# A change to a kernel

A Trainium2 kernel in raw Bass. Each change is traced through the code before it is run; then its result is given, and at the end why.

## The inputs

The reference program's inputs, by name, type and shape:

~~~text
x: float32 [64, 32, 256]
ctx_768: float32 [64, 257, 192]
L0_xattn_Wq: float32 [256, 256]
L0_xattn_bq: float32 [256]
L0_xattn_Wk: float32 [192, 256]
L0_xattn_bk: float32 [256]
L0_xattn_Wv: float32 [192, 256]
L0_xattn_bv: float32 [256]
L0_xattn_Wo: float32 [256, 256]
L0_xattn_bo: float32 [256]
L0_attn_Wq: float32 [256, 256]
L0_attn_bq: float32 [256]
L0_attn_Wk: float32 [256, 256]
L0_attn_bk: float32 [256]
L0_attn_Wv: float32 [256, 256]
L0_attn_bv: float32 [256]
L0_attn_Wo: float32 [256, 256]
L0_attn_bo: float32 [256]
L0_ffn_w_shared_in: float32 [256, 512]
L0_ffn_w_shared_out: float32 [256, 256]
L0_ffn_w1_shared: float32 [256, 512]
L0_ffn_w2: float32 [8, 256, 256]
L0_ffn_w_gate: float32 [256, 8]
L0_ffn_gate_bias: float32 [8]
~~~

## The kernel

This version passes the check below. Parts that the changes do not touch are left out, as marked.

~~~python
import concourse.bass as bass
from concourse import mybir
from contextlib import ExitStack
f32 = mybir.dt.float32
f32r = mybir.dt.float32r
ALU = mybir.AluOpType
ACT = mybir.ActivationFunctionType
AX = mybir.AxisListType
B, T, D = 64, 32, 256
S, C = 257, 192
H, HD = 16, 16
P = 128
# ... lines 13 to 19 left out
KT = 2
# ... lines 21 to 27 left out
def perceiver_kernel(nc, x, ctx, xwq, xbq, xwk, xbk, xwv, xbv, xwo, xbo, awq, abq, awk, abk, awv, abv,
                     awo, abo, w_in, w_out, w1, w2, w_gate, gate_bias, out):
    stack = ExitStack()
    with stack:
        def sb(name, shape, dt=f32, on=stack):
            return on.enter_context(nc.sbuf_tensor(name, shape, dt))
        def sem(name, on=stack):
            return on.enter_context(nc.semaphore(name))
        pb = stack.enter_context(nc.psum_tensor("pb", [P, 8, 512], f32))
        ident = sb("ident", [P, P])
# ... lines 38 to 52 left out
        raw_in = sem("raw_in")
        ROWS = (slice(0, 64), slice(64, P))
        RAW_LOADS = 13
        def apart(eng):
            eng.nop(nofuse=True)
        cross = ExitStack()
        with cross:
            def sc(name, shape, dt=f32):
                return sb(name, shape, dt, cross)
# ... lines 62 to 70 left out
            CXl = [sc(f"CXl{k}", [P, 2, KT, P]) for k in range(2)]
            CXh = [sc(f"CXh{k}", [P, KT, 2, C - P]) for k in range(2)]
            ctx_in = [sem(f"ctx_in{k}", cross) for k in range(2)]
            ctx_v = ctx[:, 0:KT * P, :].rearrange("b (p t) c -> b p t c", t=KT)
            LOADS = 64
            def load_context(sp, n, k):
                for x in range(2):
                    src = ctx_v[n * 2 + x] if isinstance(n, int) else ctx_v[bass.ds(n * 2 + x, 1)].rearrange("a p t c -> p (a t) c")
                    sp.dma_start(CXl[k][:, x], src[:, :, 0:P]).then_inc(ctx_in[k], 16)
                    sp.dma_start(CXh[k][:, :, x], src[:, :, P:C]).then_inc(ctx_in[k], 16)
            pro = ExitStack()
            with pro:
# ... lines 83 to 103 left out
                x_in = [sem(f"x_in{b}", pro) for b in range(4)]
                wq_in, kv_in, bias_in, cl_in = (sem(n, pro) for n in ("wq_in", "kv_in", "bias_in", "cl_in"))
                consts, const_step = (sem(n, pro) for n in ("consts", "const_step"))
                stats, aggr, eps_added, rstd_ready, shift_step, xn_dve, xn_act, bq_scaled = (
                    sem(n, pro) for n in ("stats", "aggr", "eps_added", "rstd_ready", "shift_step", "xn_dve", "xn_act", "bq_scaled"))
                xt_done, xt_hi, xt_lo, q_done, q_hi, q_lo = (
                    sem(n, pro) for n in ("xt_done", "xt_hi", "xt_lo", "q_done", "q_hi", "q_lo"))
                wq_hi, wq_lo, kv_hi, kv_lo = (sem(n, pro) for n in ("wq_hi", "wq_lo", "kv_hi", "kv_lo"))
                cl_t, cl_hi, cl_lo, left_k, left_v, kl_hi, kl_lo = (
                    sem(n, pro) for n in ("cl_t", "cl_hi", "cl_lo", "left_k", "left_v", "kl_hi", "kl_lo"))
                x_v = x.rearrange("b t d -> (b t) d").rearrange("(n p) d -> p n d", p=P)
                with nc.Block() as block:
# ... lines 116 to 129 left out
                    def _(pool):
# ... lines 131 to 133 left out
                        nc.gpsimd.memset(ident[:], 0.0)
# ... lines 135 to 138 left out
                        nc.gpsimd.affine_select(out=ident[:], in_=ident[:], compare_op=ALU.not_equal, fill=1.0,
# ... lines 140 to 209 left out
                    def _(dve):
# ... lines 211 to 268 left out
                        last.then_inc(kl_lo, 1)
                        dve.wait_ge(consts, 1)
                        nc.vector.tensor_reduce(half_mask[:], head_mask[:].rearrange("p (r h) -> p h r", r=2), AX.X, ALU.add)
                        nc.vector.tensor_reduce(pair_mask[:], head_mask[:].rearrange("p (j e) -> p e j", e=2), AX.X, ALU.add)
                        nc.vector.tensor_reduce(stacked_id[:], ident[:].rearrange("p (b q) -> p q b", q=T), AX.X, ALU.add)
                        split_q(3)
                    @block.tensor
                    def _(pe):
                        def transpose_x(b):
                            pe.wait_ge(xn_dve, b + 1)
                            pe.wait_ge(xn_act, b + 1)
                            for c in range(DC):
                                if b >= 2:
                                    pe.wait_ge(xt_lo, 2 * (b - 2) + c + 1)
                                for t in range(4):
                                    last = nc.tensor.transpose(pb[:, 2 * (b % 2) + c, P * t:P * t + P],
                                                               xn[:, 4 * b + t, c * P:c * P + P], ident[:])
                                last.then_inc(xt_done, 1)
                        def project(b):
                            pe.wait_ge(xt_lo, 2 * b + 2)
                            for co in range(DC):
                                if b:
                                    pe.wait_ge(q_lo, 2 * b + co - 1)
                                cs = slice(co * P, co * P + P)
                                bs = slice(512 * b, 512 * b + 512)
                                for ci in range(DC):
                                    for m, (w, t) in enumerate(((WQh, xTh), (WQh, xTl), (WQl, xTh))):
                                        last = nc.tensor.matmul(pb[:, 4 + co, :], w[:, ci, cs], t[:, ci, bs],
                                                                start=(ci, m) == (0, 0), stop=(ci, m) == (1, 2))
                                last.then_inc(q_done, 1)
                        pe.wait_ge(consts, 1)
                        transpose_x(0)
                        transpose_x(1)
                        pe.wait_ge(wq_lo, 1)
                        project(0)
                        transpose_x(2)
                        pe.wait_ge(cl_in, 16)
                        nc.tensor.transpose(pb[:, 6, 0:B], ctxl[:, 0:P], ident[0:B, 0:B])
                        nc.tensor.transpose(pb[0:64, 6, B:2 * B], ctxl[:, P:C], ident[0:B, 0:B]).then_inc(cl_t, 1)
                        project(1)
                        transpose_x(3)
                        project(2)
                        pe.wait_ge(kv_lo, 1)
                        pe.wait_ge(cl_lo, 1)
                        def last_token(v, bank, off):
                            for c in range(DC):
                                cs = slice(c * P, c * P + P)
                                o = pb[:, bank, off + c * B:off + c * B + B]
                                nc.tensor.matmul(o, KVh[:, v, 0, cs], CL[:, 0, :], start=True, stop=False)
                                nc.tensor.matmul(o, KVh[:, v, 0, cs], CL[:, 1, :], start=False, stop=False)
                                nc.tensor.matmul(o, KVl[:, v, 0, cs], CL[:, 0, :], start=False, stop=False)
                                nc.tensor.matmul(o, KVh[0:64, v, 1, cs], CL[0:64, 2, :], start=False, stop=False)
                                nc.tensor.matmul(o, KVh[0:64, v, 1, cs], CL[0:64, 3, :], start=False, stop=False)
                                last = nc.tensor.matmul(o, KVl[0:64, v, 1, cs], CL[0:64, 2, :], start=False, stop=True)
                            return last
                        last_token(1, 6, 256).then_inc(left_v, 1)
                        last_token(0, 7, 0).then_inc(left_k, 1)
                        project(3)
            NP = B // 2
            TR = [sc(f"TR{k}", [P, 2, 3 * KT * P], f32r) for k in range(2)]
            KR = [sc(f"KR{k}", [P, DC, 2, 2, SP_], f32r) for k in range(2)]
            VR = [sc(f"VR{k}", [P, 2, KT, D]) for k in range(2)]
            QB = [sc(f"QB{k}", [P, 2, DC, HG, T], f32r) for k in range(2)]
            SC = [sc(f"SC{k}", [P, NHG, S]) for k in range(2)]
            PR = [sc(f"PR{k}", [P, NHG, S]) for k in range(2)]
            PTs = [sc(f"PTs{k}", [P, KT, NHG * P]) for k in range(2)]
            PL = sc("PL", [P, NHG, G])
            neg_max = [sc(f"neg_max{k}", [P, NHG]) for k in range(2)]
            sums = [sc(f"sums{k}", [P, NHG, 2]) for k in range(2)]
            recip = sc("recip", [P, NHG, G])
            RST, PST = sc("RST", [P, NHG * G, T]), sc("PST", [P, NHG * G, T])
            parts = [sc(f"part{k}", [P, DC * G, T]) for k in range(2)]
            recip_rows = sc("recip_rows", [P, DC * P])
            xwo_raw = OT[:, NT - DC:NT].rearrange("p t c n -> p t (c n)")
            def w2_raw(i):
                return OT[:, bass.ds(i, 1)].rearrange("p t c n -> p t (c n)")
# ... lines 345 to 354 stand in the diff
            LOW, HIGH = slice(0, 2 * KT * P), 2 * KT * P
            CHANNELS = ((LOW, psT), (slice(HIGH, HIGH + KT * P), psT[:, 0:KT * P]))
            def reach(eng, s, value):
                if not isinstance(value, int) or value > 0:
                    eng.wait_ge(s, value)
            def over_pairs(eng, step):
                for j in range(2):
                    step(0, j, j)
                with eng.Fori(1, NG - 1) as i:
                    for j in range(2):
                        step(i, j, i * 2 + j)
                for j in range(2):
                    step(NG - 1, j, (NG - 1) * 2 + j)
            def before(p, n):
                return not isinstance(p, int) or p < n
            def after(p, n):
                return not isinstance(p, int) or p > n
            with nc.Block() as block:
                @block.sync
                def _(sp):
                    sp.dma_start(xwo_raw, xwo.rearrange("(c p) n -> p c n", p=P)).then_inc(wo_in, 16)
                    sp.dma_start(xbo_rows[:], xbo.rearrange("(a n) -> a n", a=1).broadcast_to([P, D])).then_inc(wo_in, 16)
                    for k, w in enumerate((awq, awk, awv, awo)):
                        sp.dma_start(aw_raw[:, k], w.rearrange("(o p) n -> p o n", p=P)).then_inc(raw_in, 16)
                    for k, w in enumerate((w_in, w1)):
                        sp.dma_start(wi_raw[:, :, k, :], w.rearrange("(c p) n -> p c n", p=P)).then_inc(raw_in, 16)
                    for row in (0, 32):
                        sp.dma_start(abo_raw[row:row + 1, :], abo.rearrange("(a n) -> a n", a=1)).then_inc(raw_in, 16)
                    with nc.allow_non_contiguous_dma(reason="biases, one element per partition"):
                        for k, b in enumerate((xbv, abq, abk, abv)):
                            sp.dma_start(bcol[:, k, :], b.rearrange("(c p) -> p c", p=P)).then_inc(raw_in, 16)
                    sp.dma_start(gate_b[:], gate_bias.rearrange("(a n) -> a n", a=1).broadcast_to([P, E])).then_inc(raw_in, 16)
                    def step(i, j, p):
                        if before(p, NP - 2):
                            sp.wait_ge(t_done, p * 2 + 2)
                            load_context(sp, p + 2, j)
                        if j == 0:
                            reach(sp, w2_hi, i)
                            src = w2_v[i:i + 1] if isinstance(i, int) else w2_v[bass.ds(i, 1)]
                            sp.dma_start(w2_raw(i), src.rearrange("a p n -> p a n")).then_inc(w2_in, 16)
                    over_pairs(sp, step)
                @block.gpsimd
                def _(pool):
                    for k in range(2):
                        last_i = nc.gpsimd.memset(KR[k][:, :, :, :, S:SP_].bitcast(f32), 0.0)
                    last_i.then_inc(pads, 1)
                    def queries(b, k):
                        reach(pool, s_done, (b - 1) * 2)
                        for part, q in enumerate((QTh, QTl)):
                            src = q[:, :, bass.ds(b * T, T)].bitcast(f32).unsqueeze(2).broadcast_to([P, DC, HG, T])
                            msk = half_mask[:].unsqueeze(1).unsqueeze(3).broadcast_to([P, DC, HG, T])
                            last = nc.gpsimd.tensor_tensor(QB[k][:, part], src, msk, ALU.mult)
                        last.then_inc(q_ready, 1)
                    def last_keys(p, k):
                        reach(pool, s_done, (p - 1) * 4)
                        src = KL[:, bass.ds(p * 2, 2), :, :].bitcast(f32).rearrange("p x c h -> p c h x")
                        for c in range(DC):
                            last = nc.gpsimd.tensor_copy(KR[k][:, c, :, :, LAST:S].rearrange("p h x o -> p h (x o)"), src[:, c])
                        last.then_inc(key_ready, 1)
                    def last_probabilities(b, k, col):
                        pool.wait_ge(exp_done, (b + 1) * 4)
                        apart(pool)
                        nc.gpsimd.tensor_copy(PL[:, :, col], PR[k][:, :, LAST]).then_inc(pl_copied, 1)
                    def spread(i):
                        reach(pool, rt_done, i)
                        pool.wait_ge(recip_done, i * 2 + 2)
                        apart(pool)
                        sid = stacked_id[:].unsqueeze(1).broadcast_to([P, NHG * G, T])
                        nc.gpsimd.tensor_tensor(RST[:], sid, recip[:].rearrange("p g b -> p (g b)").unsqueeze(2).broadcast_to([P, NHG * G, T]),
                                                ALU.mult).then_inc(rst_ready, 1)
                        pool.wait_ge(pl_copied, i * 4 + 4)
                        nc.gpsimd.tensor_tensor(PST[:], sid, PL[:].rearrange("p g b -> p (g b)").unsqueeze(2).broadcast_to([P, NHG * G, T]),
                                                ALU.mult).then_inc(pst_ready, 1)
                    queries(0, 0)
                    last_keys(0, 0)
                    def step(i, j, p):
# ... lines 431 to 434 left out
                        if before(p, NP - 1):
# ... lines 436 to 439 left out
                        if j == 0:
                            reach(pool, pst_ready, i)
                        last_probabilities(a, 0, 2 if j else 0)
                        if j == 1:
                            pool.wait_ge(w2_in, i * 16 + 16)
                            apart(pool)
                            raw = w2_raw(i)
                            nc.gpsimd.tensor_copy(W2h[:, bass.ds(i, 1), :], raw).then_inc(w2_hi, 1)
                            pool.wait_ge(w2_hi, i + 1)
                            apart(pool)
                            nc.gpsimd.tensor_tensor(W2l[:, bass.ds(i, 1), :], raw, W2h[:, bass.ds(i, 1), :].bitcast(f32), ALU.subtract)
                            pool.wait_ge(wo_in, 32)
                            xt = X[:, bass.ds(i, 1), :]
                            nc.gpsimd.tensor_tensor(xt, xt, xbo_rows[:].unsqueeze(1), ALU.add)
                            if isinstance(i, int) and i == 0:
                                nc.gpsimd.tensor_copy(XWOh[:], xwo_raw).then_inc(wo_hi, 1)
                                pool.wait_ge(wo_hi, 1)
# ... lines 457 to 461 left out
                def _(act):
                    def context_hi(n, k, part):
                        cols, ps = CHANNELS[part]
                        act.wait_ge(t_done, n * 2 + part + 1)
                        nc.scalar.activation(TR[k][:, 0, cols], ps, ACT.Copy).then_inc(t_hi, 1)
                    def reciprocal_rows(i):
                        act.wait_ge(rt_done, i + 1)
                        reach(act, m_free, i)
                        nc.scalar.activation(recip_rows[:], psM[1], ACT.Copy).then_inc(m_copied, 1)
                    def keys_hi(n, k):
                        act.wait_ge(k_done, n + 1)
                        reach(act, s_done, (n - 1) * 4)
# ... lines 474 to 476 left out
                    def values(n, k):
                        act.wait_ge(v_done, n + 1)
                        reach(act, pv_done, (n - 1) * 2)
# ... lines 480 to 482 left out
                    def exponentials(b, k, n, par, gs):
                        for g in gs:
                            act.wait_ge(clipped, b * 4 + g + 1)
                            if g == 0:
                                reach(act, pt_done, b - 1)
                                reach(act, pl_copied, b - 1)
                            if g == 0 and k == 0:
                                reach(act, recip_done, n - 1)
                            nc.scalar.activation(PR[k][:, g, :], SC[k][:, g, :], ACT.Exp, bias=neg_max[k][:, g:g + 1], scale=-1.0,
                                                 accum_out=sums[par][:, g, k:k + 1]).then_inc(exp_done, 1)
                    def weights(b, k, kts):
                        reach(act, pv_done, b - 1)
# ... lines 495 to 502 left out
                    def step(i, j, p):
# ... lines 504 to 508 left out
                        if before(p, NP - 1):
# ... lines 510 to 513 left out
                        if before(p, NP - 2):
                            context_hi(p + 2, j, 0)
                        exponentials(a, 0, p, j, (1, 2, 3))
                        if before(p, NP - 2):
# ... lines 518 to 522 left out
                    exponentials(B - 1, 1, NP - 1, 1, (2, 3))
# ... lines 524 to 527 left out
                def _(dve):
                    def context_lo(n, k, part):
                        cols, ps = CHANNELS[part]
                        dve.wait_ge(t_hi, n * 2 + part + 1)
                        nc.vector.tensor_tensor(TR[k][:, 1, cols], ps, TR[k][:, 0, cols].bitcast(f32), ALU.subtract).then_inc(t_lo, 1)
                    def keys_lo(n, k, c):
                        dve.wait_ge(k_hi, n * 2 + c + 1)
                        nc.vector.scalar_tensor_tensor(KR[k][:, c, 1, :, 0:LAST], psK[c].rearrange("p (x n) -> p x n", x=2), bk[:, c:c + 1],
                                                       KR[k][:, c, 0, :, 0:LAST].bitcast(f32), ALU.add, ALU.subtract).then_inc(k_lo, 1)
                    def clip(b, k, c):
                        dve.wait_ge(s_done, b * 2 + c + 1)
                        reach(dve, exp_done, (b - 1) * 4)
                        for r in range(2):
                            g = 2 * c + r
                            nc.vector.tensor_scalar(SC[k][:, g, :], psS[r][:, 0:S], -CLAMP, CLAMP, ALU.max, ALU.min,
                                                    accum_out=neg_max[k][:, g:g + 1]).then_inc(clipped, 1)
                    def weights(b, k):
                        reach(dve, pv_done, b - 1)
                        dve.wait_ge(pt_done, b + 1)
                        nc.vector.tensor_copy(PTs[k][:, 1, :], psP[1]).then_inc(pt_dve, 1)
                    def reciprocals(n, k, i):
                        dve.wait_ge(exp_done, n * 8 + 8)
                        if k == 0:
                            reach(dve, rst_ready, i)
                        nc.vector.reciprocal(recip[:, :, 2 * k:2 * k + 2], sums[k][:]).then_inc(recip_done, 1)
                    def finish_first(i):
                        o = psO.rearrange("p (cb e q) -> p cb e q", e=2, q=T)
                        dve.wait_ge(rt_done, i + 1)
                        vl = VLT[:, :, bass.ds(i * G, G)].unsqueeze(3).broadcast_to([P, DC, G, T])
                        nc.vector.tensor_tensor(parts[0][:].rearrange("p (c b) q -> p c b q", c=DC),
                                                psM[0].rearrange("p (c b q) -> p c b q", c=DC, b=G), vl, ALU.mult).then_inc(fin_step, 1)
                        dve.wait_ge(fin_step, i * 3 + 1)
                        nc.vector.scalar_tensor_tensor(parts[1][:], o[:, :, 0, :], pair_mask[:, 0:1], parts[0][:],
                                                       ALU.mult, ALU.add).then_inc(fin_step, 1)
                    def finish_odd(i):
                        o = psO.rearrange("p (cb e q) -> p cb e q", e=2, q=T)
                        dve.wait_ge(fin_step, i * 3 + 2)
                        nc.vector.scalar_tensor_tensor(parts[0][:], o[:, :, 1, :], pair_mask[:, 1:2], parts[1][:],
                                                       ALU.mult, ALU.add).then_inc(fin_step, 1)
                    def finish_scale(i):
                        dve.wait_ge(fin_step, i * 3 + 3)
                        dve.wait_ge(m_copied, i + 1)
                        nc.vector.tensor_tensor(OT[:, bass.ds(i, 1), :, :].rearrange("p a c t -> p (a c t)"),
                                                parts[0][:].rearrange("p cb q -> p (cb q)"), recip_rows[:],
                                                ALU.mult).then_inc(m_free, 1)
                    context_lo(0, 0, 0)
                    context_lo(0, 0, 1)
                    context_lo(1, 1, 0)
                    for c in range(DC):
                        keys_lo(0, 0, c)
                    context_lo(1, 1, 1)
                    def step(i, j, p):
                        a = p * 2
                        clip(a, 0, 0)
                        if j == 1 and after(i, 0):
                            finish_odd(i - 1)
                        if after(p, 0):
                            weights(a - 2, 0)
                        clip(a, 0, 1)
                        if after(p, 0):
                            reciprocals(p - 1, 1 - j, i)
                        if before(p, NP - 1):
                            keys_lo(p + 1, 1 - j, 0)
                        if after(p, 0):
                            weights(a - 1, 1)
                        clip(a + 1, 1, 0)
                        if before(p, NP - 2):
                            context_lo(p + 2, j, 0)
                        if before(p, NP - 1):
                            keys_lo(p + 1, 1 - j, 1)
                        if j == 1 and after(i, 0):
                            finish_scale(i - 1)
                        clip(a + 1, 1, 1)
                        if before(p, NP - 2):
                            context_lo(p + 2, j, 1)
                        if j == 0 and after(i, 0):
                            finish_first(i - 1)
                    over_pairs(dve, step)
                    weights(B - 2, 0)
                    reciprocals(NP - 1, 1, NG)
                    weights(B - 1, 1)
                    finish_first(NG - 1)
                    finish_odd(NG - 1)
# ... lines 611 to 629 stand in the diff
                        if phase == 0:
                            pe.wait_ge(t_lo, n * 2 + 2)
                        else:
                            pe.wait_ge(k_crossed, n + 1)
                        for m, (w, t) in enumerate(PASSES):
                            for h in ((0, 1), (1, 0))[phase]:
                                c = h ^ phase
                                last = nc.tensor.matmul(psK[c], KV[w][ROWS[h], 0, 0, c * P:c * P + P], TR[k][ROWS[h], t, LOW],
                                                        start=(phase, m) == (0, 0), stop=False, skip_group_check=True)
                        for m, (w, t) in enumerate(PASSES):
                            for h in ((0, 1), (1, 0))[phase]:
                                c = h ^ phase
                                last = nc.tensor.matmul(psK[c][:, h * KT * P:h * KT * P + KT * P], KV[w][ROWS[h], 0, 1, c * P:c * P + P],
                                                        TR[k][ROWS[h], t, HIGH:HIGH + KT * P], start=False, stop=(phase, m) == (1, 2),
                                                        skip_group_check=True)
                        last.then_inc(k_done if phase else k_crossed, 1)
                    def value_low(k, kt, swapped):
                        for m, (w, t) in enumerate(PASSES):
                            for h in range(2):
                                x = h ^ swapped
                                o = (x * KT + kt) * P
                                last = nc.tensor.matmul(psP[x][:, D * kt:D * kt + D], TR[k][ROWS[h], t, o:o + P], KV[w][ROWS[h], 1, 0, :],
                                                        start=(swapped, kt, m) == (1, 0, 0), stop=(swapped, kt, m) == (0, KT - 1, 2),
                                                        skip_group_check=True)
                        return last
                    def value_high(k, kt):
                        for m, (w, t) in enumerate(PASSES):
                            for x in range(2):
                                o = HIGH + kt * P
                                nc.tensor.matmul(psP[x][:, D * kt:D * kt + D], TR[k][ROWS[x], t, o:o + P], KV[w][ROWS[x], 1, 1, :],
                                                 start=False, stop=False, skip_group_check=True)
                    def values(n, k, phase):
                        if phase == 0:
                            pe.wait_ge(t_lo, n * 2 + 2)
                            reach(pe, pt_act, (n - 1) * 2)
                            reach(pe, pt_dve, (n - 1) * 2)
                            value_low(k, 0, 1)
                            value_low(k, 1, 1).then_inc(v_crossed, 1)
                        else:
                            pe.wait_ge(v_crossed, n + 1)
                            for kt in range(KT):
                                value_high(k, kt)
                            value_low(k, 0, 0)
                            value_low(k, 1, 0).then_inc(v_done, 1)
                    def scores(b, x, n, k, c):
                        pe.wait_ge(k_lo, n * 2 + c + 1)
                        if c == 0:
                            pe.wait_ge(key_ready, n + 1)
                            pe.wait_ge(q_ready, b + 1)
                        reach(pe, clipped, (b * 2 + c) * 2)
                        for m, (qa, kb) in enumerate(PASSES):
                            for h in range(2):
                                q = QB[x][ROWS[h], qa, c, :, :].rearrange("p h q -> p (h q)")
                                last = nc.tensor.matmul(psS[h][:, 0:SP_], q, KR[k][ROWS[h], c, kb, x, :], start=m == 0, stop=m == 2)
                        last.then_inc(s_done, 1)
                    def transpose_weights(b, k, phase):
                        if phase == 0:
                            pe.wait_ge(exp_done, b * 4 + 4)
                        else:
                            pe.wait_ge(pt_crossed, b + 1)
                        apart(pe)
                        for g in range(NHG):
                            for h in ((0, 1), (1, 0))[phase]:
                                kt = h ^ phase
                                o = P * g + 64 * h
                                last = nc.tensor.transpose(psP[kt][:, o:o + 64], PR[k][ROWS[h], g, P * kt:P * kt + P], ident[ROWS[h], ROWS[h]])
                        last.then_inc(pt_done if phase else pt_crossed, 1)
                    def weigh(k, par, j):
                        for kt in range(KT):
                            for c in range(DC):
                                o = (c * G + j) * 64
                                for jj in range(4):
                                    r = slice(32 * jj, 32 * jj + 32)
                                    last = nc.tensor.matmul(psO[r, o:o + 64], VR[par][:, k, kt, c * P + 32 * jj:c * P + 32 * jj + 32],
                                                            PTs[k][:, kt, (c * 4 + jj) * 64:(c * 4 + jj) * 64 + 64],
                                                            start=(j, kt, c) == (0, 0, 0),
                                                            stop=(j, kt, c) == (G - 1, KT - 1, DC - 1), skip_group_check=True)
                        last.then_inc(pv_done, 1)
                    def finish(i, keys_out):
                        pe.wait_ge(rst_ready, i + 1)
                        pe.wait_ge(pst_ready, i + 1)
                        pe.wait_ge(k_lo, keys_out)
                        for m, rst in enumerate((PST, RST)):
                            for par in range(2):
                                o = psM[m][ROWS[par], :].rearrange("p (c n) -> p c n", c=DC)
                                rhs = rst[:].rearrange("p (c e b) q -> p e c (b q)", c=DC, e=2)[:, par]
# ... lines 716 to 729 stand in the diff
                        scores(a, 0, p, j, 0)
                        if j == 1 and after(i, 0):
                            pe.wait_ge(fin_step, i * 3 - 2)
                            pe.wait_ge(m_copied, i)
                        if more:
                            keys(p + 1, 1 - j, 0)
                        if after(p, 0):
                            pe.wait_ge(v_evac, p + 1)
                            transpose_weights(a - 2, 0, 0)
                        scores(a, 0, p, j, 1)
                        if after(p, 0):
                            transpose_weights(a - 2, 0, 1)
                        if more:
                            keys(p + 1, 1 - j, 1)
                        if after(p, 0):
                            pe.wait_ge(pt_act, p * 2 - 1)
                            pe.wait_ge(pt_dve, p * 2 - 1)
                            transpose_weights(a - 1, 1, 0)
                            if j == 1:
# ... lines 749 to 757 stand in the diff
                            weigh(1, 1 - j, 1 if j else 3)
                        if isinstance(p, int) and p == 0:
# ... lines 760 to 770 stand in the diff
                    pe.wait_ge(v_evac, NP)
                    transpose_weights(B - 2, 0, 0)
                    transpose_weights(B - 2, 0, 1)
                    pe.wait_ge(pt_act, NP * 2 - 1)
                    pe.wait_ge(pt_dve, NP * 2 - 1)
                    transpose_weights(B - 1, 1, 0)
                    weigh(0, 1, 2)
                    transpose_weights(B - 1, 1, 1)
                    pe.wait_ge(pt_act, NP * 2)
                    pe.wait_ge(pt_dve, NP * 2)
                    weigh(1, 1, 3)
                    finish(NG - 1, NP * 2)
        AWh, AWl = sb("AWh", [P, 4, DC, D], f32r), sb("AWl", [P, 4, DC, D], f32r)
        WIh, WIl = sb("WIh", [P, DC, 2, 2 * HID], f32r), sb("WIl", [P, DC, 2, 2 * HID], f32r)
        WSh, WSl = sb("WSh", [P, DC, D], f32r), sb("WSl", [P, DC, D], f32r)
        WGh, WGl = sb("WGh", [P, DC, E], f32r), sb("WGl", [P, DC, E], f32r)
        bias_rows = sb("bias_rows", [P, D], f32r)
        ones_row = sb("ones_row", [P, P], f32r)
        decay = sb("decay", [P, T])
        KTm = sb("KTm", [P, DC, TOK])
        V = OT[:].rearrange("p t c n -> p t (c n)")
        def split_mm(o, pairs, start=True, stop=True):
            n = len(pairs)
            for a, (lhs, rhs) in enumerate(pairs):
                for m, (p, q) in enumerate(((0, 0), (0, 1), (1, 0))):
                    last = nc.tensor.matmul(o, lhs[p], rhs[q], start=start and (a, m) == (0, 0), stop=stop and (a, m) == (n - 1, 2))
            return last
        KB = [sb(f"KB{k}", [P, DC, G, HG, T]) for k in range(2)]
        VM = [sb(f"VM{k}", [P, G, D]) for k in range(2)]
        cols, cols_i = sb("cols", [P, E]), sb("cols_i", [P, E], mybir.dt.int32)
        def block_keys(t, k, c):
            src = KTm[:, c, bass.ds(t * P, P)].rearrange("p (b q) -> p b q", b=G).unsqueeze(2).broadcast_to([P, G, HG, T])
            msk = half_mask[:].unsqueeze(1).unsqueeze(3).broadcast_to([P, G, HG, T])
            return nc.gpsimd.tensor_tensor(KB[k][:, c], src, msk, ALU.mult)
        QS = [sb(f"QS{k}", [P, DC, P]) for k in range(2)]
        logit, shifted, expo, prob = (sb(n, [P, H, T]) for n in ("logit", "shifted", "expo", "prob"))
        probT = sb("probT", [P, H, T])
        nmax, psum_, prec = (sb(n, [P, H]) for n in ("nmax", "psum_", "prec"))
        names = ("staged", "kb_ready", "s_done", "logit_ready", "nmax_ready", "shift_ready", "exp_done", "psum_ready",
                 "prec_ready", "prob_ready", "probT_ready", "pv_done", "even_ready", "both_ready", "o_hi", "o_lo",
                 "j_done", "x2_ready", "st_ready", "mv_ready", "ve_ready", "rs_ready", "xn_ready", "kt_done", "g_hi",
                 "g_lo", "lg_done", "l_done", "lg_read", "gneg_ready", "gexp_done", "th_done", "half_ready",
                 "hid_ready", "grec_ready", "gprob_ready", "top_ready", "idx_ready", "idf_ready", "hot0_ready", "hot_ready",
                 "gw_ready", "m_done", "ht_hi", "ht_lo", "ex_done", "acc_chain", "weighted_ready", "pair_sum",
                 "pairs_ready", "tile_done", "stored")
        F = {n: sem("f_" + n) for n in names}
        psO2, psJ, psG = pb[:, 1, :], pb[:, 2, :], pb[:, 3, :]
        psS2 = (pb[:, 0, 0:D], pb[:, 1, 0:D])
        def wait(eng, name, value):
            if not isinstance(value, int) or value > 0:
                eng.wait_ge(F[name], value)
        def scores(pe, t, k):
            wait(pe, "kb_ready", t * 2 + 2)
            wait(pe, "staged", t + 1)
            wait(pe, "logit_ready", t)
            apart(pe)
            for c in range(DC):
                for b in range(G):
                    for r in range(2):
                        last = nc.tensor.matmul(psS2[r][T * b:T * b + T, P * c:P * c + P], QS[k][ROWS[r], c, T * b:T * b + T],
                                                KB[k][ROWS[r], c, b].rearrange("p h q -> p (h q)"), start=c == 0, stop=c == DC - 1,
                                                skip_group_check=True)
            last.then_inc(F["s_done"], 1)
        def stage(act, t, k):
            wait(act, "s_done", t - 1)
            wait(act, "pv_done", t - 1)
            nc.scalar.activation(QS[k][:], QT[:, :, bass.ds(t * P, P)], ACT.Copy)
            for b in range(G):
                r = slice(T * b, T * b + T)
                last = nc.scalar.activation(VM[k][r, b:b + 1, :], V[r, bass.ds(t, 1), :], ACT.Copy)
            last.then_inc(F["staged"], 1)
        def masked(dve, t):
            wait(dve, "s_done", t + 1)
            nc.vector.tensor_tensor(logit[:].rearrange("p (r h) k -> p r h k", r=2), pb[:, 0:2, 0:D].rearrange("p r (h k) -> p r h k", k=T),
                                    decay[:].unsqueeze(1).unsqueeze(1).broadcast_to([P, 2, H // 2, T]), ALU.add).then_inc(F["logit_ready"], 1)
        def row_max(dve, t):
            wait(dve, "logit_ready", t + 1)
# ... lines 848 to 914 left out
        def residual(dve, u):
# ... lines 916 to 919 left out
            apart(dve)
            nc.vector.bn_stats(st2[:], xu.rearrange("p a n -> p (a n)")).then_inc(F["st_ready"], 1)
            wait(dve, "st_ready", u + 1)
            apart(dve)
            nc.vector.bn_aggr(mv2[:], st2[:]).then_inc(F["mv_ready"], 1)
        def deviation(pool, u):
            wait(pool, "mv_ready", u + 1)
            wait(pool, "xn_ready", u)
            apart(pool)
# ... lines 929 to 938 left out
        with blk:
# ... lines 940 to 947 left out
            (o_hi, o_lo, y_done, x1_ready, st_ready, mv_ready, ve_ready, rs_ready, xn_done, tr_done, tr_hi, tr_lo,
             p_done, p_evac, bq4_ready, cols_step) = (sem("a_" + n, blk) for n in (
# ... lines 950 to 955 left out
            (ws_in, wg_in, dist_step, awt_done, wi_hi, wi_lo, aw_hi, aw_lo, s_g_hi, rows_zero) = (sem("w_" + n, blk) for n in (
                 "ws_in", "wg_in", "dist_step", "awt_done", "wi_hi", "wi_lo", "aw_hi", "aw_lo", "s_g_hi", "rows_zero"))
            with nc.Block() as block:
# ... lines 959 to 1028 left out
                def _(dve):
# ... lines 1030 to 1042 left out
                    def step(k, first, last):
# ... lines 1044 to 1050 left out
                        for t in range(4):
                            dve.wait_ge(st_ready, k * 4 + t + 1)
                            apart(dve)
# ... lines 1054 to 1088 left out
                    def statistics(k, t):
                        dve.wait_ge(x1_ready, k * 4 + t + 1)
                        apart(dve)
# ... lines 1092 to 1102 left out
                def _(pool):
                    def step(k, first, last):
# ... lines 1105 to 1112 left out
                        apart(pool)
# ... lines 1114 to 1143 left out
                def _(pe):
                    def turn_weights():
                        pe.wait_ge(raw_in, 16 * RAW_LOADS)
                        for k in range(4):
                            for ic in range(DC):
                                for oc in range(DC):
                                    mm = nc.tensor.transpose(pb[:, 4 + k, ic * D + oc * P:ic * D + oc * P + P],
                                                             aw_raw[:, k, oc, ic * P:ic * P + P], ident[:])
# ... lines 1152 to 1169 left out
                    def step(k, first, last):
# ... lines 1171 to 1185 left out
                        for c in range(DC):
# ... lines 1187 to 1190 left out
                            for t in range(4):
                                pe.wait_ge(xn_done, k * 4 + t + 1)
                                mm = nc.tensor.transpose(pb[:, 4 + c, P * t:P * t + P], xnb[:, t, c * P:c * P + P], ident[:])
# ... lines 1194 to 1202 left out
        with fin:
# ... lines 1204 to 1232 left out
            with nc.Block() as block:
# ... lines 1234 to 1241 left out
                def _(pool):
# ... lines 1243 to 1246 left out
                    def add_unit4(t):
# ... lines 1248 to 1253 left out
                        apart(pool)
# ... lines 1255 to 1317 left out
                def _(dve):
# ... lines 1319 to 1341 left out
                    def step(s, par):
# ... lines 1343 to 1375 left out
                        if hides(s):
                            wait(dve, "gprob_ready", s + 1)
                            apart(dve)
                            nc.vector.max(top8[:], gprob[:]).then_inc(F["top_ready"], 1)
                            wait(dve, "top_ready", s + 1)
                            apart(dve)
# ... lines 1382 to 1413 left out
                def _(pe):
# ... lines 1415 to 1430 left out
                    def step(s, par):
                        u, po = s + 1, 1 - par
                        if hides(s):
                            wait(pe, "xn_ready", s + 1)
                            wait(pe, "ht_lo", s)
                            for c in range(DC):
                                last = nc.tensor.transpose(psG[:, P * c:P * c + P], xn2[:, P * c:P * c + P], ident[:])
# ... lines 1438 to 1450 left out
                        if hides(s):
                            wait(pe, "hid_ready", s * 2 + 2)
                            wait(pe, "lg_read", s + 1)
                            for a in range(2):
                                for c in range(DC):
                                    o = (a * DC + c) * P
                                    last = nc.tensor.transpose(psG[:, o:o + P], hid[:, a, P * c:P * c + P], ident[:])
# ... lines 1458 to 1492 left out
~~~

## The check

Each version is built for the chip and then run in the instruction-level simulator with its race detector on. The run must end, and the outputs must be finite and agree with the reference within bounds. A version can fail by a data race, a semaphore race, a deadlock, NaN or inf, wrong values, a read of memory that it has not written, or a refusal by the build. The simulator fills memory that was never written with NaN and refuses most reads of bytes that still belong to an earlier tile. The race detector takes semaphore waits and drains, with what follows from them, as order. Queue order serves between TensorE's matmuls and transposes, except in the row-tile case below; on another engine it does not order a compute instruction's write after an earlier compute instruction's read, whatever the distance. It also counts as data races, when nothing orders them, two engines on one PSUM bank and 32-partition quadrant, reads included; two matmuls from different row tiles of one tiling mode into one bank and quadrant; and two Pool instructions in which different Q7 cores both read or both write the same 16 partitions, the cores being counted from each operand's start partition. A wait on an engine's compute instruction covers its earlier compute instructions. Most reads of SBUF or PSUM bytes last written under another tensor's name are refused, padding included.

## Change 1, to the kernel above

~~~diff
--- before.py
+++ after.py
@@ -345,10 +345,10 @@
             names = ("t_done", "t_hi", "t_lo", "k_done", "k_hi", "k_lo", "q_ready", "key_ready", "v_done", "v_evac",
                      "s_done", "clipped", "m_free", "exp_done", "pl_copied", "pt_done", "pt_act",
                      "pt_dve", "pv_done", "recip_done", "rst_ready", "pst_ready", "rt_done", "fin_step",
-                     "w2_in", "w2_hi", "wo_in", "wo_hi", "pads", "k_crossed", "v_crossed", "pt_crossed", "m_copied")
+                     "w2_in", "w2_hi", "wo_in", "wo_hi", "pads", "k_crossed", "v_crossed", "pt_crossed", "m_copied", "t_crossed")
             (t_done, t_hi, t_lo, k_done, k_hi, k_lo, q_ready, key_ready, v_done, v_evac, s_done, clipped,
              m_free, exp_done, pl_copied, pt_done, pt_act, pt_dve, pv_done, recip_done, rst_ready, pst_ready,
-             rt_done, fin_step, w2_in, w2_hi, wo_in, wo_hi, pads, k_crossed, v_crossed, pt_crossed, m_copied) = (sem(n, cross) for n in names)
+             rt_done, fin_step, w2_in, w2_hi, wo_in, wo_hi, pads, k_crossed, v_crossed, pt_crossed, m_copied, t_crossed) = (sem(n, cross) for n in names)
             psK, psP, psS, psO, psM = (pb[:, 0, :], pb[:, 1, :]), (pb[:, 2, :], pb[:, 3, :]), (pb[:, 4, :], pb[:, 5, :]), pb[:, 6, :], (pb[:, 0, 0:DC * P], pb[:, 1, 0:DC * P])
             psT = pb[:, 7, :]
             w2_v = w2.rearrange("e (c p) n -> (e c) p n", p=P)
@@ -611,19 +611,28 @@
                     finish_scale(NG - 1)
                 @block.tensor
                 def _(pe):
-                    def transpose_low(n, k, loads):
-                        pe.wait_ge(ctx_in[k], loads)
-                        reach(pe, t_lo, n * 2)
+                    def transpose_low(n, k, loads, h):
+                        if h == 0:
+                            pe.wait_ge(ctx_in[k], loads)
+                            reach(pe, t_lo, n * 2)
+                        else:
+                            pe.wait_ge(t_crossed, n * 2 + 1)
+                        apart(pe)
                         for x in range(2):
                             for t in range(KT):
-                                o = (x * KT + t) * P
-                                last = nc.tensor.transpose(psT[:, o:o + P], CXl[k][:, x, t, :], ident[:])
-                        last.then_inc(t_done, 1)
-                    def transpose_high(n, k):
-                        pe.wait_ge(t_lo, n * 2 + 1)
+                                o = (x * KT + t) * P + 64 * h
+                                last = nc.tensor.transpose(psT[:, o:o + 64], CXl[k][ROWS[h], x, t, :], ident[ROWS[h], ROWS[h]])
+                        last.then_inc(t_done if h else t_crossed, 1)
+                    def transpose_high(n, k, h):
+                        if h == 0:
+                            pe.wait_ge(t_lo, n * 2 + 1)
+                        else:
+                            pe.wait_ge(t_crossed, n * 2 + 2)
+                        apart(pe)
                         for t in range(KT):
-                            last = nc.tensor.transpose(psT[:, t * P:t * P + P], CXh[k][:, t].rearrange("p x c -> p (x c)"), ident[:])
-                        last.then_inc(t_done, 1)
+                            o = t * P + 64 * h
+                            last = nc.tensor.transpose(psT[:, o:o + 64], CXh[k][ROWS[h], t].rearrange("p x c -> p (x c)"), ident[ROWS[h], ROWS[h]])
+                        last.then_inc(t_done if h else t_crossed, 1)
                     PASSES = ((0, 0), (0, 1), (1, 0))
                     KV = (KVh, KVl)
                     def keys(n, k, phase):
@@ -716,14 +725,18 @@
                                 last = nc.tensor.matmul(o, head_rows[:, par, ROWS[par]], rhs, start=True, stop=True, skip_group_check=True)
                         last.then_inc(rt_done, 1)
                     pe.wait_ge(pads, 1)
-                    transpose_low(0, 0, LOADS)
-                    transpose_high(0, 0)
+                    for h in range(2):
+                        transpose_low(0, 0, LOADS, h)
+                    for h in range(2):
+                        transpose_high(0, 0, h)
                     keys(0, 0, 0)
                     keys(0, 0, 1)
-                    transpose_low(1, 1, LOADS)
+                    for h in range(2):
+                        transpose_low(1, 1, LOADS, h)
                     values(0, 0, 0)
                     values(0, 0, 1)
-                    transpose_high(1, 1)
+                    for h in range(2):
+                        transpose_high(1, 1, h)
                     def step(i, j, p):
                         a = p * 2
                         more = before(p, NP - 1)
@@ -749,9 +762,11 @@
                                 reach(pe, fin_step, i * 3)
                             weigh(0, 1 - j, 0 if j else 2)
                             transpose_weights(a - 1, 1, 1)
+                        if before(p, NP - 2):
+                            transpose_low(p + 2, j, i * LOADS + 2 * LOADS, 0)
                         scores(a + 1, 1, p, j, 0)
                         if before(p, NP - 2):
-                            transpose_low(p + 2, j, i * LOADS + 2 * LOADS)
+                            transpose_low(p + 2, j, i * LOADS + 2 * LOADS, 1)
                         if after(p, 0):
                             pe.wait_ge(pt_act, p * 2)
                             pe.wait_ge(pt_dve, p * 2)
@@ -760,11 +775,13 @@
                             pe.wait_ge(v_evac, 1)
                         if more:
                             values(p + 1, 1 - j, 0)
+                        if before(p, NP - 2):
+                            transpose_high(p + 2, j, 0)
                         scores(a + 1, 1, p, j, 1)
+                        if before(p, NP - 2):
+                            transpose_high(p + 2, j, 1)
                         if j == 0 and after(i, 0):
                             finish(i - 1, p * 2 + 4)
-                        if before(p, NP - 2):
-                            transpose_high(p + 2, j)
                         if more:
                             values(p + 1, 1 - j, 1)
                     over_pairs(pe, step)
~~~

### Trace

1. The hunks, in order.
- Names and unpacking: one new semaphore, `t_crossed`, in `cross`.
- `transpose_low` / `transpose_high`: each is split by `h` into two halves of 64 input rows. They read `CXl`/`CXh` at `ROWS[h]` and `ident[ROWS[h], ROWS[h]]`, and write 64-column pieces of `psT` (bank 7). `h == 0` increments `t_crossed`; `h == 1` increments `t_done`.
- Prologue: both halves back to back for contexts 0 and 1.
- Step, low: half 0 moves ahead of `scores(a + 1, 1, p, j, 0)`; half 1 stays at the old place.
- Step, high: half 0 goes after `values(..., 0)` and before `scores(a + 1, 1, p, j, 1)`. Half 1 goes after those scores and before `finish`.

2. Names and slots. The string is appended last, and the variable `t_crossed` is appended last in the unpacking, so every older name keeps its position. `sem(n, cross)` makes it fresh. One more semaphore and no new buffer: there is nothing to add up.

3. Operand shapes, low. `CXl[k]` is [128, 2, 2, 128], so `CXl[k][ROWS[h], x, t, :]` is [64, 128]. The identity block is [64, 64] at the same start partition, 0 or 64. The output is [128, 64] fp32. For h = 1, is `ident[64:128, 64:128]` still an identity? It is the lower diagonal block of a 128 by 128 identity, built by the memset and the `affine_select`; yes. The Trainium skill's TensorE page requires the row position to match the operands' start partition at 0/32/64/96, and both operands start together. The form is that of `transpose_weights`, with its `PR[k][ROWS[h], ...]` and `psP[kt][:, o:o + 64]`.

4. Columns, low. `o = (x * KT + t) * P + 64 * h` gives starts 0, 128, 256, 384 for h = 0 and 64, 192, 320, 448 for h = 1. Together they fill 512 columns, one bank. The old output column was `(x*KT+t)*128 + partition`; input row 64h+r now lands at `o + r`, the same column. Values are unchanged.

5. Columns, high. `CXh[k][ROWS[h], t]` is [64, 2, 64], rearranged to [64, 128]. Starts are 0, 128 and then 64, 192, covering the 256 columns that `CHANNELS[1]` reads. Does a transpose starting over the bank destroy the earlier half? By the Trainium skill's PSUM page a first matmul clears the written bits over the bank but not the data, and no later piece accumulates onto these columns. Both halves stay readable.

6. Row tiles on one bank. Halves 0 and 1 are different row tiles writing the same bank and all four quadrants, so queue order does not serve; a wait is needed at every change of half.
- low h0 to low h1: `pe.wait_ge(t_crossed, n * 2 + 1)`.
- low h1 to high h0: `pe.wait_ge(t_lo, n * 2 + 1)`. DVE increments `t_lo` after `t_hi`, which ACT increments after `t_done` 2n+1, which is low h1's increment.
- high h0 to high h1: `t_crossed` at 2n+2.
- high h1 of n-1 to low h0 of n: `reach(pe, t_lo, n * 2)`, through the same chain.
For n = 0 that last wait is skipped, but the predecessor belongs to the earlier block, and no transpose with t-counts precedes. All increments sit on the last transpose of their half, and each half has a single row tile, so a completion covers its siblings in queue order.

7. Counts of `t_crossed`. Prologue: low(0) gives 1, waited at 1; high(0) gives 2, waited at 2; low(1) gives 3, waited at 3; high(1) gives 4, waited at 4. Step p = 0 is context 2: 5 and 6, waited at 2*2+1 = 5 and 6. Middle, p = 15, n = 17: 35 and 36. Last, p = 29, n = 31: 63 and 64. The steps p = 30 and 31 fail `before(p, NP - 2)` with NP = 32 at all four calls. Can a different increment meet a wait? The next increment is always issued by PE after the wait in question, so no.

8. `t_done` keeps 2n+1 and 2n+2. SP's `sp.wait_ge(t_done, p * 2 + 2)` before reloading `CXl[j]`, `CXh[j]` is met only by high h1 of context p. Half 1 is behind half 0 by `t_crossed`, so both halves' reads are covered. Half 1 itself has no `ctx_in` wait; half 0 waited for `loads` on the same queue. Each context adds 4 * 16 = 64; i = 0 asks 128, which contexts 0 and 2 give on slot 0, and 1 and 3 on slot 1.

9. Readers of `psT`. `context_hi` waits `t_done` n*2+part+1, the increment of half 1, so it never reads bank 7 while a half is still to come. `context_lo` waits `t_hi`. The writer returns only on `t_lo`. Scores placed between the halves write banks 4 and 5; `finish` writes banks 0 and 1 and `values` banks 2 and 3. No bank is shared.

10. Does the earlier low half 0 close a cycle? At step p it asks `t_lo` ≥ 2p+4, which is `context_lo(p + 1, 1 - j, 1)`, at the end of DVE's step p-1 (prologue for p = 0). PE has already passed `scores(a, 0, p, j, 1)`, whose `reach(pe, clipped, (b * 2 + c) * 2)` asks 4a+2, met only by `clip(a, 0, 0)` in DVE's step p, later on that queue. So the `t_lo` condition is already implied. Its `ctx_in` wait needs SP at step p: `t_done` 2p+2 came two steps earlier, and `w2_hi` i comes from Pool's step 2i-1, which the printed lines tie to earlier batches only.

11. Does the earlier high half 0 close a cycle? It asks `t_lo` ≥ 2p+5: `context_lo(p + 2, j, 0)`, after `clip(a + 1, 1, 0)`. That clip needs `scores(a + 1, 1, p, j, 0)`, issued before. It also needs ACT's `context_hi(p + 2, j, 0)`, on `t_done` 2p+5 from low half 1, issued before. Could ACT stand behind something that PE issues later? ACT's lines 504 to 513 are partly left out. However, the passing `finish` waits `k_lo` 2p+4, and the DVE instruction giving that, `keys_lo(p + 1, 1 - j, 1)`, stands after this `context_lo`. So this `context_hi` cannot need `finish`. Nor can it need `clip(a + 1, 1, 1)`, which DVE also issues later. It cannot need phase 1 of `values(p + 1)`, since that stood behind the old `transpose_high`, itself waiting for this `t_lo`. A direct ACT wait on the late scores remains: `keys_hi(p + 1)` asks `s_done` only 4p, batches up to a-1. No cycle appears in j = 0 or j = 1.

12. `scores(a + 1, 1, p, j, 1)` now follows the t_lo wait. Its own conditions, `k_lo` 2p+2 and `clipped` 4(a+1)+2, are met by DVE no later than that `context_lo`. `finish` at j = 0 now comes after high half 1, whose wait is PE's own half 0; it is not starved.

13. Overwrites of `TR[j]` by ACT. `context_hi(p + 2, j, ·)` follows `t_done` from transposes issued after `values(p, j, 1)` at step p-1. That call's `v_done` was waited by ACT's `values`, and PE passes `v_evac` p+1 before this step's transposes, so both row tiles' reads are finished.

14. Weighing. The riskiest new access is high half 1 writing bank 7 after half 0 with scores between; `pe.wait_ge(t_crossed, n * 2 + 2)` closes it. The riskiest order is high half 0 ahead of the scores, closed in step 11 apart from unseen ACT lines that the old order constrains. No fault is found; the forecast is a pass.

Verdict before the run: it passes the check (chance of passing: 90 in 100).

### Result

The version passed the check. It also gave the right result on a Trainium2 chip.

## Why change 1 passed

A near version failed with a data race:

~~~text
PsumBankConflict: PSUM bank conflict (core 0): PE WRITE(pb) and the earlier PE WRITE(pb) both use PSUM bank 7, partitions 0-31, and nothing orders them: the earlier instruction is PE instruction #110 and engine PE is only synchronized with PE instructions through #106. PSUM collision: two Tensor Engine matmuls from different row tiles (stationary operands at SBUF partitions 0 and 64, tiling mode 64x128) write the same PSUM bank quadrant (partitions 0-127 and 0-127) without ordering. The PE array runs different row tiles of one tiling mode concurrently; on trn2 this is NRT error 1004 (PSUM_COLLISION) at 4 or more fp32 columns per matmul and silently wrong sums at 1-2 columns.
[cut]
~~~

From that version to this one (the hunks that bear on the fault; one other is left out):

~~~diff
--- before.py
+++ after.py
@@ -616,20 +616,22 @@
                             pe.wait_ge(ctx_in[k], loads)
                             reach(pe, t_lo, n * 2)
-                            apart(pe)
+                        else:
+                            pe.wait_ge(t_crossed, n * 2 + 1)
+                        apart(pe)
                         for x in range(2):
                             for t in range(KT):
                                 o = (x * KT + t) * P + 64 * h
                                 last = nc.tensor.transpose(psT[:, o:o + 64], CXl[k][ROWS[h], x, t, :], ident[ROWS[h], ROWS[h]])
-                        if h:
-                            last.then_inc(t_done, 1)
+                        last.then_inc(t_done if h else t_crossed, 1)
                     def transpose_high(n, k, h):
                         if h == 0:
                             pe.wait_ge(t_lo, n * 2 + 1)
-                            apart(pe)
+                        else:
+                            pe.wait_ge(t_crossed, n * 2 + 2)
+                        apart(pe)
                         for t in range(KT):
                             o = t * P + 64 * h
                             last = nc.tensor.transpose(psT[:, o:o + 64], CXh[k][ROWS[h], t].rearrange("p x c -> p (x c)"), ident[ROWS[h], ROWS[h]])
-                        if h:
-                            last.then_inc(t_done, 1)
+                        last.then_inc(t_done if h else t_crossed, 1)
                     PASSES = ((0, 0), (0, 1), (1, 0))
                     KV = (KVh, KVl)
~~~

The place most easily broken is bank 7. Each context transpose is now two row tiles, at SBUF partitions 0 and 64, and both write all four quadrants of `psT`. The Trainium skill's PSUM page, the check's rule and the message agree that queue order does not separate different row tiles of one tiling mode on one bank and quadrant.

The lines that hold it are `last.then_inc(t_done if h else t_crossed, 1)` with `pe.wait_ge(t_crossed, n * 2 + 1)` in the low pair and `pe.wait_ge(t_crossed, n * 2 + 2)` in the high pair. The other two changes of half are held by `pe.wait_ge(t_lo, n * 2 + 1)` and `reach(pe, t_lo, n * 2)`, since `t_lo` follows `t_hi`, which follows `t_done`.

In the printed hunk the near version differs in this, and in running `apart(pe)` only before half 0. Its half 1 waits for nothing, and its half 0 increments nothing. Its message reports two PE writes to bank 7, with stationary operands at partitions 0 and 64, the earlier being #110 while PE is synchronized only through #106. It does not name source lines; the pair is likely the last transpose of low half 0 and one of low half 1 in the first prologue call.

The passing kernel's full 128-row transposes had no second row tile within a context. This version also gave the right result on a chip.

The trace in hindsight. The forecast was right. Step 6 decided it, with step 7's counts, which recount correctly: 1 to 4 in the prologue, 5 and 6 for context 2, 63 and 64 for context 31.

Step 13 is false at p = 0: "PE passes `v_evac` p+1 before this step's transposes". There `pe.wait_ge(v_evac, 1)` stands after both halves of `transpose_low`; only p > 0 waits earlier. The conclusion survives: ACT waits for `t_done`, whose transposes PE issues after `values(0, 0, 1)`, and a wait on an engine's compute instruction covers its earlier compute instructions.

Step 11 rested partly on left-out ACT lines, and step 10 on partly left-out Pool lines; the run's completion settles both deadlock doubts for this program.

To carry over. When a full-height transpose is split into two row tiles that write the same PSUM bank and quadrants, check every change of row tile, within a pair and between pairs, for a wait on the completion of the last instruction of the tile before.
